# A change to a kernel

A Trainium2 kernel in raw Bass. Each change is traced through the code before it is run; then its result is given, and at the end why.

## The inputs

The reference program's inputs, by name, type and shape:

~~~text
x: float32 [16, 64, 256]
ctx_1024: float32 [16, 1601, 256]
L0_xattn_Wq: float32 [256, 1024]
L0_xattn_Wk: float32 [256, 1024]
L0_xattn_Wv: float32 [256, 1024]
L0_xattn_Wo: float32 [1024, 256]
L0_attn_qkv_w: float32 [768, 256]
L0_attn_qkv_b: float32 [768]
L0_attn_out_w: float32 [256, 256]
L0_attn_out_b: float32 [256]
L0_ffn_gate_w: float32 [8, 256]
L0_ffn_gate_bias: float32 [8]
L0_ffn_w1: float32 [8, 256, 256]
L0_ffn_w3: float32 [8, 256, 256]
L0_ffn_w2: float32 [8, 256, 256]
L0_ffn_sw1: float32 [512, 256]
L0_ffn_sw3: float32 [512, 256]
L0_ffn_sw2: float32 [256, 512]
~~~

## The kernel

This version passes the check below. Parts that the changes do not touch are left out, as marked.

~~~python
from contextlib import ExitStack
import numpy as np
import concourse.bass as bass
from concourse import mybir
ALU = mybir.AluOpType
ACT = mybir.ActivationFunctionType
AX = mybir.AxisListType
F32 = mybir.dt.float32
F32R = mybir.dt.float32r
P = 128
NB, T, D, S = 16, 64, 256, 1601
H, DH = 16, 64
KT = D // P
TOK = NB * T
NT = TOK // P
NU = 2 * NB
NC = -(-S // P)
CW = [P] * (NC - 1) + [S - (NC - 1) * P]
SP = 1602
HQ = 8 * T
LAG = 3
NP_, NH_ = 4, 4
BANK = [0, 1, 2] * 4 + [1]
BANK_AGO = [4, 2, 4] + [3] * 9 + [2]
PIECES = [(0, 384), (384, 384), (768, 384), (1152, SP - 1152)]
PV_GROUPS = [(0, 3), (3, 3), (6, 3), (9, 3), (12, 1)]
SCALE = DH ** -0.5
EPS = 1e-5
H2, DH2 = 16, 16
SCALE2 = DH2 ** -0.5
NE, NSH, INTER = 8, 2, 256
NX = NE + NSH
BIG = 1e30
def cross_attention(nc, x, ctxT, ctx, Wq, WkT, Wv, Wo, ident_d, ident, x1, stats, mv, lnt):
    with ExitStack() as stack:
        def sb(name, shape, dt=F32):
            return stack.enter_context(nc.sbuf_tensor(name, shape, dt))
        def sem(name):
            return stack.enter_context(nc.semaphore(name))
        sT = sb("sT", [P, NC, HQ])
        pex = sb("pex", [P, NP_, HQ])
        pT_hi = sb("pT_hi", [P, NH_, HQ], F32R)
        pT_lo = sb("pT_lo", [P, NH_, HQ], F32R)
        ctx_raw = sb("ctx_raw", [P, 7, D])
        ctx_hi = sb("ctx_hi", [P, NC, D], F32R)
        ctx_lo = sb("ctx_lo", [P, NC, D], F32R)
        ctxT_raw = sb("ctxT_raw", [P, KT, PIECES[2][1] + PIECES[3][1]])
        ctxT_hi = sb("ctxT_hi", [P, KT, SP], F32R)
# ... lines 49 to 59 left out
        cmax = sb("cmax", [P, 4])
        acc = sb("acc", [P, HQ])
        rinv = sb("rinv", [P, 4 * T])
        pcT = sb("pcT", [P, KT, HQ])
        attT = sb("attT", [P, H // 2, 2, T])
        ones = sb("ones", [P, T])
        ps_s = stack.enter_context(nc.psum_tensor("ps_s", [P, 3, 512], F32))
        ps_o = stack.enter_context(nc.psum_tensor("ps_o", [P, KT, 512], F32))
        ps_c = stack.enter_context(nc.psum_tensor("ps_m", [P, 512], F32))
        ps_x = stack.enter_context(nc.psum_tensor("ps_x", [P, 512], F32))
        ps_y = stack.enter_context(nc.psum_tensor("ps_y", [P, 512], F32))
        x_in = [sem("x_first_in"), sem("x_rest_in")]
        wq_in = [sem(f"wq_in{h}") for h in range(2)]
        wk_in = [sem(f"wk_in{h}") for h in range(2)]
        ident_in = sem("ident_in")
        wvo_in = sem("wvo_in")
        ctxT_in = [sem(f"ctxT_in{j}") for j in range(4)]
        ctx_in = [sem(f"ctx_in{g}") for g in range(5)]
        pad_set = sem("pad_set")
        ln_chain = sem("ln_chain")
        ln_var = sem("ln_var")
        ln_root = sem("ln_root")
        xn_ready = sem("xn_ready")
        xt_ps = sem("xt_ps")
        xT_ready = sem("xT_ready")
        q_ps = sem("q_ps")
        qx_ready = sem("qx_ready")
        qy_ready = sem("qy_ready")
        qk_ps = sem("qk_ps")
        qk_hi_ready = sem("qk_hi_ready")
        qk_ready = sem("qk_ready")
        ctxT_hi_ready = sem("ctxT_hi_ready")
        ctxT_ready = sem("ctxT_ready")
        ctx_hi_ready = sem("ctx_hi_ready")
        ctx_ready = sem("ctx_ready")
        s_ps = sem("s_ps")
        s_ready = sem("s_ready")
        max_done = sem("max_done")
        maxT_ps = sem("maxT_ps")
        cmax_ready = sem("cmax_ready")
        cmax_ps = sem("cmax_ps")
        sub_done = sem("sub_done")
        exp_done = sem("exp_done")
        hi_done = sem("hi_done")
        lo_done = sem("lo_done")
        acc_done = sem("acc_done")
        sum_ps = sem("sum_ps")
        rinv_ready = sem("rinv_ready")
        pv_done = sem("pv_done")
        pc0_ready = sem("pc0_ready")
        pc1_ready = sem("pc1_ready")
        att_ps = sem("att_ps")
        att_ready = sem("att_ready")
        out_ps = sem("out_ps")
        out_ready = sem("out_ready")
        x1_stats_ready = sem("x1_stats_ready")
        def wait(eng, s, count):
            if not isinstance(count, int) or count > 0:
                eng.wait_ge(s, count)
        def over_slots(eng, slot):
            for u0 in range(2):
                for c in range(NC):
                    slot(0, u0, c)
            with eng.Fori(0, NU // 8 - 1) as i:
                for u0 in range(2, 10):
                    for c in range(NC):
                        slot(i * 2, u0, c)
            for u0 in range(NU - 6, NU + 2):
                for c in range(NC):
                    slot(0, u0, c)
        def scored(u0):
            return u0 < NU
        def weighed(u0):
            return 1 <= u0 <= NU
        def finished(u0):
            return u0 >= 2
        def next_q(u0):
            return u0 % 4 == 2 and u0 < NU - 2
        def next_qk(u0):
            return u0 % 4 in (0, 3) and u0 < NU - 1
        def qk_half(u0):
            return u0 % 4 != 3
        def has_out(u0):
            return u0 >= 5 and u0 % 4 == 1
        def keys(c):
            return slice(P * c, P * c + CW[c])
        def ctxT_place(j):
            return ctxT_raw[:, :, 384 * (j % 2):384 * (j % 2) + PIECES[j][1]]
        def ctx_place(g):
            c, n = PV_GROUPS[g]
            k = 6 if g == 4 else 3 * (g % 2)
            return ctx_raw[0:CW[c], k:k + n, :]
        def even_odd(a):
            return a[:, 0:4 * T], a[:, 4 * T:8 * T]
# ... lines 154 to 156 left out
        def _(sp):
            ctxT_v = ctxT.rearrange("b (t p) s -> b p t s", p=P)
            ctx_v = ctx[:, 0:(NC - 1) * P, :].rearrange("b (c p) d -> b p c d", p=P)
            def load_ctxT(b, j):
                k, w = PIECES[j][0], min(PIECES[j][1], S - PIECES[j][0])
                sp.dma_start(ctxT_place(j)[:, :, 0:w],
                             ctxT_v[bass.ds(b, 1), :, :, k:k + w].rearrange("b p t s -> p (b t) s")
                             ).then_inc(ctxT_in[j], 16)
            def load_ctx(b, g):
                c, n = PV_GROUPS[g]
                if c < NC - 1:
                    sp.dma_start(ctx_place(g), ctx_v[bass.ds(b, 1), :, c:c + n, :].rearrange("b p c d -> p (b c) d")
                                 ).then_inc(ctx_in[g], 16)
                else:
                    sp.dma_start(ctx_place(g), ctx[bass.ds(b, 1), P * c:S, :].rearrange("b p d -> p b d")
                                 ).then_inc(ctx_in[g], 16)
# ... lines 173 to 176 left out
            def load_wq(h):
                sp.dma_start(wq[:, :, 512 * h:512 * h + 512], Wq_v[:, :, 512 * h:512 * h + 512]).then_inc(wq_in[h], 16)
            def load_wkT(h):
                sp.dma_start(wkT[:, 4 * h:4 * h + 4, :], WkT_v[:, 4 * h:4 * h + 4, :]).then_inc(wk_in[h], 16)
# ... lines 181 to 186 left out
            sp.dma_start(x1[:, 1:NT, :], x_tiles[:, 1:NT, :]).then_inc(x_in[1], 16)
            for j in range(2, 4):
                sp.wait_ge(ctxT_ready, j - 1)
                load_ctxT(0, j)
            for g in (0, 1, 4):
                load_ctx(0, g)
            sp.dma_start(wv[:], Wv.rearrange("(t p) n -> p t n", p=P)).then_inc(wvo_in, 16)
            sp.dma_start(wo[:], Wo.rearrange("(t p) n -> p t n", p=P)).then_inc(wvo_in, 16)
            for g in range(2, 4):
                sp.wait_ge(ctx_ready, g - 1)
                load_ctx(0, g)
            with sp.Fori(0, NB - 1) as b:
                for j in range(4):
                    sp.wait_ge(ctxT_ready, b * 4 + (j + 3))
                    load_ctxT(b + 1, j)
                for g in (0, 1, 4, 2, 3):
                    sp.wait_ge(ctx_ready, b * 5 + {0: 3, 1: 4, 4: 5, 2: 6, 3: 7}[g])
                    load_ctx(b + 1, g)
        @block.gpsimd
        def _(pool):
            pool.memset(ctxT_place(3)[:, :, S - SP:], 0.0).then_inc(pad_set, 1)
            pool.memset(ones[:], 1.0).then_inc(pad_set, 1)
            def split_ctxT(b, j):
                k, w = PIECES[j]
                pool.wait_ge(ctxT_hi_ready, b * 4 + j + 1)
                pool.tensor_tensor(ctxT_lo[:, :, k:k + w], ctxT_place(j),
                                   ctxT_hi[:, :, k:k + w].bitcast(F32), ALU.subtract).then_inc(ctxT_ready, 1)
            def split_ctx(b, g):
                c, n = PV_GROUPS[g]
                w = CW[c]
                pool.wait_ge(ctx_hi_ready, b * 5 + g + 1)
                pool.tensor_tensor(ctx_lo[0:w, c:c + n, :], ctx_place(g),
                                   ctx_hi[0:w, c:c + n, :].bitcast(F32), ALU.subtract).then_inc(ctx_ready, 1)
            for j in range(4):
                split_ctxT(0, j)
            def slot(i, u0, c):
                if u0 % 2 == 0 and 2 <= u0 < NU and c == 0:
                    split_ctxT(i * 2 + u0 // 2, 3)
                if u0 % 2 == 0 and u0 < NU and c in (6, 9, 12):
                    split_ctx(i * 2 + u0 // 2, c // 3 - 2)
                if u0 % 2 == 1 and u0 < NU and c in (2, 4):
                    split_ctx(i * 2 + u0 // 2, c // 2 + 2)
                if u0 % 2 == 1 and u0 < NU - 1 and c in (3, 6, 9):
                    split_ctxT(i * 2 + (u0 + 1) // 2, c // 3 - 1)
                if weighed(u0):
                    w = CW[c]
                    m0, m = NC * (u0 - 1) + c, i * (4 * NC) + (NC * (u0 - 1) + c)
                    pool.wait_ge(hi_done, m + 1)
                    pool.tensor_tensor(pT_lo[0:w, m0 % NH_, :], pex[0:w, m0 % NP_, :],
                                       pT_hi[0:w, m0 % NH_, :].bitcast(F32), ALU.subtract).then_inc(lo_done, 1)
            over_slots(pool, slot)
        @block.scalar
        def _(act):
            def roots(k, tiles):
                act.wait_ge(ln_var, k + 1)
                act.activation(lnt[:, 1, tiles], lnt[:, 0, tiles], ACT.Sqrt).then_inc(ln_root, 1)
            def split_ctxT(b, j):
                k, w = PIECES[j]
                act.wait_ge(ctxT_in[j], b * 16 + 16)
                act.activation(ctxT_hi[:, :, k:k + w], ctxT_place(j), ACT.Copy).then_inc(ctxT_hi_ready, 1)
            def split_ctx(b, g):
                c, n = PV_GROUPS[g]
                w = CW[c]
                act.wait_ge(ctx_in[g], b * 16 + 16)
                act.activation(ctx_hi[0:w, c:c + n, :], ctx_place(g), ACT.Copy).then_inc(ctx_hi_ready, 1)
            def take_xT(k):
                act.wait_ge(xt_ps, k + 1)
                act.activation(xT[:].rearrange("p t q -> p (t q)"), ps_x[:, 0:KT * P], ACT.Copy).then_inc(xT_ready, 1)
            def take_q(k, ps):
                act.wait_ge(q_ps, k * 2 + 2)
                act.activation(qT[:, 4:8, :].rearrange("p m q -> p (m q)"), ps[:], ACT.Copy).then_inc(qy_ready, 1)
            def take_qk(k, g, t, pss):
                act.wait_ge(qk_ps, k * 4 + (2 * g + t + 1))
                for o, ps in enumerate(pss):
                    act.activation(qk_hi[:, g, t, :, 4 * T * o:4 * T * o + 4 * T],
                                   ps[:].rearrange("p (b q) -> p b q", b=2), ACT.Copy, scale=SCALE
                                   ).then_inc(qk_hi_ready, 1)
            roots(0, slice(0, 1))
# ... lines 265 to 273 left out
            def slot(i, u0, c):
                n, n0, w = i * (4 * NC) + (NC * u0 + c), NC * u0 + c, CW[c]
                m, m0 = i * (4 * NC) + (NC * (u0 - 1) + c), NC * (u0 - 1) + c
                if next_qk(u0) and c in (8, 11):
                    take_qk(i + (u0 + 1) // 4, qk_half(u0), c // 11, (ps_x, ps_y))
                if finished(u0) and c == 2:
                    act.wait_ge(pv_done, i * (4 * NC) + NC * (u0 - 1))
                    act.activation(pcT[:, 0, :], ps_o[:, 0, :], ACT.Copy).then_inc(pc0_ready, 1)
                if scored(u0):
                    if c == 0:
                        act.wait_ge(s_ps, n + 1)
                    else:
                        act.wait_ge(max_done, i * 48 + (12 * u0 + c))
                    if weighed(u0):
                        act.wait_ge(sub_done, m + 1)
                    act.activation(sT[0:w, c, :], ps_s[0:w, BANK[c], :], ACT.Copy).then_inc(s_ready, 1)
                if weighed(u0):
                    act.wait_ge(sub_done, m + 1)
                    act.activation(pex[0:w, m0 % NP_, :], pex[0:w, m0 % NP_, :], ACT.Exp).then_inc(exp_done, 1)
                    act.wait_ge(exp_done, m + 1)
                    wait(act, pv_done, m + 1 - NH_)
                    act.activation(pT_hi[0:w, m0 % NH_, :], pex[0:w, m0 % NP_, :], ACT.Copy).then_inc(hi_done, 1)
                if u0 % 2 == 0 and 2 <= u0 < NU and c == 0:
                    act.wait_ge(s_ps, n)
                    split_ctxT(i * 2 + u0 // 2, 3)
                if u0 % 2 == 0 and u0 < NU and c in (6, 9, 12):
                    g = c // 3 - 2
                    wait(act, pv_done, i * (4 * NC) + (NC * (u0 - 1) + sum(PV_GROUPS[g])))
                    split_ctx(i * 2 + u0 // 2, g)
                if u0 % 2 == 1 and u0 < NU and c in (2, 4):
                    g = c // 2 + 2
                    wait(act, pv_done, i * (4 * NC) + (NC * (u0 - 2) + sum(PV_GROUPS[g])))
                    split_ctx(i * 2 + u0 // 2, g)
                if u0 % 2 == 1 and u0 < NU - 1 and c in (3, 6, 9):
                    act.wait_ge(s_ps, n)
                    split_ctxT(i * 2 + (u0 + 1) // 2, c // 3 - 1)
                if next_q(u0) and c == 6:
                    take_xT(i + (u0 + 2) // 4)
                if next_q(u0) and c == 8:
                    take_q(i + (u0 + 2) // 4, ps_y)
                if u0 == 0 and c == 1:
                    roots(1, slice(1, NT))
                if u0 == NU + 1 and c == 1:
                    roots(2, slice(0, NT - 1))
            over_slots(act, slot)
        @block.vector
        def _(dve):
            chain = [0]
            def link(ins):
                chain[0] += 1
                ins.then_inc(ln_chain, 1)
                dve.wait_ge(ln_chain, chain[0])
            def variances(k, tiles):
                dve.wait_ge(x_in[k], 16)
                for n in tiles:
                    last = dve.bn_stats(stats[:, n, :], x1[:, n, :])
                link(last)
                means(tiles)
            def means(tiles):
                cols = slice(tiles[0], tiles[-1] + 1)
                for n in tiles:
                    last = dve.bn_aggr(mv[:, n, :], stats[:, n, :])
                link(last)
                dve.tensor_scalar(lnt[:, 0, cols], mv[:, cols, 1], EPS, None, ALU.add).then_inc(ln_var, 1)
            def inverse_roots(k, tiles):
                cols = slice(tiles[0], tiles[-1] + 1)
                dve.wait_ge(ln_var, k + 1)
                dve.wait_ge(ln_root, k + 1)
                link(dve.reciprocal(lnt[:, 2, cols], lnt[:, 1, cols]))
                link(dve.tensor_tensor(lnt[:, 3, cols], lnt[:, 0, cols], lnt[:, 2, cols], ALU.mult))
                link(dve.tensor_tensor(lnt[:, 4, cols], lnt[:, 3, cols], lnt[:, 1, cols], ALU.add))
                link(dve.tensor_scalar(lnt[:, 5, cols], lnt[:, 4, cols], 0.5, None, ALU.mult))
                link(dve.reciprocal(lnt[:, 2, cols], lnt[:, 5, cols]))
            def normalise(k):
                at = slice(0, 1) if isinstance(k, int) and k == 0 else bass.ds(k, 1)
                dve.tensor_scalar(xn[:].unsqueeze(1), x1[:, at, :], mv[:, at, 0:1].rearrange("p n o -> p (n o)"),
                                  lnt[:, 2, at], ALU.subtract, ALU.mult).then_inc(xn_ready, 1)
            def take_q(k):
                dve.wait_ge(q_ps, k * 2 + 1)
                dve.tensor_copy(qT[:, 0:4, :].rearrange("p m q -> p (m q)"), ps_x[:]).then_inc(qx_ready, 1)
            def take_qk(k, g, t, pss):
                for o, ps in enumerate(pss):
                    dve.wait_ge(qk_hi_ready, k * 8 + (4 * g + 2 * t + o + 1))
                    at = slice(4 * T * o, 4 * T * o + 4 * T)
                    dve.scalar_tensor_tensor(qk_lo[:, g, t, :, at], ps[:].rearrange("p (b q) -> p b q", b=2), SCALE,
                                             qk_hi[:, g, t, :, at].bitcast(F32), ALU.mult, ALU.subtract
                                             ).then_inc(qk_ready, 1)
            variances(0, range(1))
            inverse_roots(0, range(1))
            normalise(0)
            take_q(0)
            take_qk(0, 0, 0, (ps_x, ps_y))
            take_qk(0, 0, 1, (ps_o[:, 0, :], ps_o[:, 1, :]))
            def slot(i, u0, c):
                n, n0, w = i * (4 * NC) + (NC * u0 + c), NC * u0 + c, CW[c]
                m, m0 = i * (4 * NC) + (NC * (u0 - 1) + c), NC * (u0 - 1) + c
                def accumulate(v0, k):
                    wk, at, at0 = CW[k], i * (4 * NC) + (NC * v0 + k), NC * v0 + k
                    dve.wait_ge(exp_done, at + 1)
                    p = pex[0:wk, at0 % NP_, :]
                    if k == 1:
                        wait(dve, sum_ps, i * 4 + v0)
                        q = pex[0:wk, (at0 - 1) % NP_, :]
                    else:
                        dve.wait_ge(acc_done, i * 48 + (12 * v0 + k - 1))
                        q = acc[0:wk, :]
                    dve.tensor_tensor(acc[0:wk, :], q, p, ALU.add).then_inc(acc_done, 1)
                if next_qk(u0) and c in (8, 11):
                    take_qk(i + (u0 + 1) // 4, qk_half(u0), c // 11, (ps_x, ps_y))
                if c == 0 and weighed(u0):
                    dve.wait_ge(maxT_ps, i * 4 + u0)
                    dve.tensor_reduce(cmax[:], ps_c[:].rearrange("p (j q) -> p j q", j=4), AX.X, ALU.max
                                      ).then_inc(cmax_ready, 1)
                if c < 2 and finished(u0):
                    accumulate(u0 - 2, NC - 2 + c)
                if u0 == NU + 1 and c == 1:
                    dve.wait_ge(x1_stats_ready, NT - 1)
                    means(range(NT - 1))
                    inverse_roots(2, range(NT - 1))
                if finished(u0) and c == 2:
                    dve.wait_ge(pv_done, i * (4 * NC) + NC * (u0 - 1))
                    dve.tensor_copy(pcT[:, 1, :], ps_o[:, 1, :]).then_inc(pc1_ready, 1)
                if weighed(u0):
                    if c == 0:
                        dve.wait_ge(cmax_ps, i * 4 + u0)
                    dve.wait_ge(s_ready, m + 1)
                    wait(dve, lo_done, m + 1 - NP_)
                    if c >= NP_:
                        dve.wait_ge(acc_done, i * 48 + (12 * (u0 - 1) + max(c - NP_, 1)))
                    elif finished(u0):
                        dve.wait_ge(acc_done, i * 48 + (12 * (u0 - 2) + (NC - NP_ + c)))
                    dve.tensor_tensor(pex[0:w, m0 % NP_, :], sT[0:w, c, :], ps_c[0:w, :], ALU.subtract
                                      ).then_inc(sub_done, 1)
                if scored(u0) and c >= 1:
                    dve.wait_ge(s_ps, n + 1)
                    if c == 1:
                        dve.wait_ge(s_ready, n)
                        wait(dve, maxT_ps, i * 4 + u0)
                        before = sT[0:w, 0, :]
                    else:
                        dve.wait_ge(max_done, i * 48 + (12 * u0 + c - 1))
                        before = smax[0:w, :]
                    dve.tensor_tensor(smax[0:w, :], ps_s[0:w, BANK[c], :], before, ALU.max).then_inc(max_done, 1)
                if weighed(u0) and c >= 3:
                    accumulate(u0 - 1, c - 2)
                if finished(u0) and c == 4:
                    dve.wait_ge(sum_ps, i * 4 + (u0 - 1))
                    wait(dve, att_ready, i * 4 + (u0 - 2))
                    dve.reciprocal(rinv[:], ps_x[:, 0:4 * T]).then_inc(rinv_ready, 1)
                if next_q(u0) and c == 2:
                    normalise(i + (u0 + 2) // 4)
                if finished(u0) and c == 5:
                    dve.wait_ge(att_ps, i * 4 + (u0 - 1))
                    wait(dve, out_ps, i + (u0 - 2) // 4)
                    dve.wait_ge(rinv_ready, i * 4 + (u0 - 1))
                    dve.tensor_tensor(attT[:, 4 * (u0 % 2):4 * (u0 % 2) + 4, (u0 - 2) // 2 % 2, :],
                                      ps_y[:, 0:4 * T].rearrange("p (m q) -> p m q", m=4),
                                      rinv[:].rearrange("p (m q) -> p m q", m=4), ALU.mult).then_inc(att_ready, 1)
                if has_out(u0) and c == 8:
                    tile = bass.ds(i + (u0 - 5) // 4, 1)
                    dve.wait_ge(out_ps, i + (u0 - 1) // 4)
                    dve.tensor_tensor(x1[:, tile, :], ps_y[:, 0:D].unsqueeze(1), x1[:, tile, :], ALU.add
                                      ).then_inc(out_ready, 1)
                    dve.wait_ge(out_ready, i + (u0 - 1) // 4)
                    dve.bn_stats(stats[:, tile, :], x1[:, tile, :]).then_inc(x1_stats_ready, 1)
                if next_q(u0) and c == 8:
                    take_q(i + (u0 + 2) // 4)
                if u0 == 0 and c == 1:
                    variances(1, range(1, NT))
                if u0 == 0 and c == 3:
                    inverse_roots(1, range(1, NT))
            over_slots(dve, slot)
        @block.tensor
        def _(pe):
            def transpose_x(k):
                pe.wait_ge(xn_ready, k + 1)
                for t in range(KT):
                    last = pe.transpose(ps_x[:, P * t:P * t + P], xn[:, P * t:P * t + P], ident[:])
                last.then_inc(xt_ps, 1)
            def make_q(ps, h):
                for m in range(4 * h, 4 * h + 4):
                    for t in range(KT):
                        last = pe.matmul(ps[:, P * (m % 4):P * (m % 4) + P], wq[:, t, P * m:P * m + P], xT[:, t, :],
                                         start=t == 0, stop=t == KT - 1)
                last.then_inc(q_ps, 1)
            def make_qk(g, t, pss):
                for m in range(4):
                    for o, ps in enumerate(pss):
                        half = slice(DH * o, DH * o + DH)
                        last = pe.matmul(ps[:].rearrange("p (b m q) -> p b m q", b=2, m=4)[:, :, m, :],
                                         wkT[half, 4 * g + m, P * t:P * t + P], qT[half, 4 * g + m, :], start=True,
                                         stop=True)
                last.then_inc(qk_ps, 1)
            pe.wait_ge(ident_in, 16)
            transpose_x(0)
            pe.wait_ge(wq_in[0], 16)
            pe.wait_ge(xT_ready, 1)
            make_q(ps_x, 0)
            pe.wait_ge(wk_in[0], 16)
            pe.wait_ge(qx_ready, 1)
            make_qk(0, 0, (ps_x, ps_y))
            make_qk(0, 1, (ps_o[:, 0, :], ps_o[:, 1, :]))
            pe.wait_ge(wq_in[1], 16)
            make_q(ps_c, 1)
            def slot(i, u0, c):
                n, n0 = i * (4 * NC) + (NC * u0 + c), NC * u0 + c
                def scores():
                    if c == 0 and u0 % 4 < 2:
                        pe.wait_ge(qk_ready, i * 8 + (8 * (u0 // 4) + 4 * (u0 % 2) + 4))
                    if u0 % 2 == 0 and c in (0, 3, 6, 9):
                        pe.wait_ge(ctxT_ready, i * 8 + (2 * u0 + c // 3 + 1))
                    wait(pe, s_ready, n + 1 - BANK_AGO[c])
                    w = CW[c]
                    for t in range(KT):
                        parts = [(ctxT_hi, qk_hi), (ctxT_lo, qk_hi), (ctxT_hi, qk_lo)]
                        for k, (a, b) in enumerate(parts):
                            last = pe.matmul(ps_s[0:w, BANK[c], :], a[:, t, keys(c)], b[:, u0 % 2, t, u0 // 2 % 2, :],
                                             start=t == 0 and k == 0, stop=t == KT - 1 and k == 2)
                    last.then_inc(s_ps, 1)
                def weigh(v0, k):
                    at, at0, w = i * (4 * NC) + (NC * v0 + k), NC * v0 + k, CW[k]
                    if v0 % 2 == 0 and (k % 3 == 0):
                        pe.wait_ge(ctx_ready, i * 10 + (5 * (v0 // 2) + k // 3 + 1))
                    pe.wait_ge(lo_done, at + 1)
                    for t in range(KT):
                        if k == 0:
                            wait(pe, (pc0_ready, pc1_ready)[t], i * 4 + v0)
                        parts = [(ctx_hi, pT_hi), (ctx_lo, pT_hi), (ctx_hi, pT_lo)]
                        for o, (a, b) in enumerate(parts):
                            last = pe.matmul(ps_o[:, t, :], a[0:w, k, P * t:P * t + P], b[0:w, at0 % NH_, :],
                                             start=k == 0 and o == 0, stop=k == NC - 1 and o == 2)
                    last.then_inc(pv_done, 1)
                if scored(u0):
                    scores()
                if weighed(u0) and c == 0:
                    v0 = u0 - 1
                    pe.wait_ge(max_done, i * 48 + (12 * v0 + 12))
                    wait(pe, sub_done, i * (4 * NC) + NC * v0)
                    for j in range(4):
                        last = pe.transpose(ps_c[:, P * j:P * j + P], smax[:, P * j:P * j + P], ident[:])
                    last.then_inc(maxT_ps, 1)
                if finished(u0) and c < LAG - 1:
                    weigh(u0 - 2, NC - LAG + c)
                if finished(u0) and c == 1:
                    weigh(u0 - 2, NC - 1)
                if weighed(u0) and c == 0:
                    pe.wait_ge(cmax_ready, i * 4 + u0)
                    for j in range(4):
                        last = pe.transpose(ps_c[:, P * j:P * j + P], cmax[:, j:j + 1].to_broadcast([P, P]), ident[:])
                    last.then_inc(cmax_ps, 1)
                if finished(u0) and c == 3:
                    pe.wait_ge(acc_done, i * 48 + (12 * (u0 - 2) + 12))
                    for o, cols in enumerate(even_odd(acc)):
                        last = pe.matmul(ps_x[T * o:T * o + T, 0:4 * T], ones[:], cols, start=True, stop=True)
                    last.then_inc(sum_ps, 1)
                if finished(u0) and c == 3:
                    if u0 == 2:
                        pe.wait_ge(wvo_in, 32)
# ... lines 532 to 540 left out
                    last.then_inc(att_ps, 1)
                if weighed(u0) and c >= LAG:
                    weigh(u0 - 1, c - LAG)
                if next_q(u0) and c == 5:
                    pe.wait_ge(rinv_ready, i * 4 + (u0 - 1))
                    transpose_x(i + (u0 + 2) // 4)
                if finished(u0) and c == 7:
                    pe.wait_ge(att_ready, i * 4 + (u0 - 1))
                if has_out(u0) and c == 7:
# ... lines 550 to 557 left out
                if next_qk(u0) and c in (7, 10):
                    k = u0 // 4 + u0 % 4 // 3
                    if c == 10:
                        pe.wait_ge(qk_ready, i * 8 + (8 * k + 4 * qk_half(u0) + 2))
                    elif u0 % 4 == 3:
                        pe.wait_ge(qx_ready, i + (k + 1))
                        pe.wait_ge(qy_ready, i + (k + 1))
                    if c == 7 and finished(u0):
                        pe.wait_ge(rinv_ready, i * 4 + (u0 - 1))
                    elif c == 7:
                        pe.wait_ge(qk_ready, 2)
                        pe.wait_ge(qy_ready, 1)
# ... lines 570 to 572 left out
def self_attention_and_experts(nc, x1, stats, mv, lnt, alibi_d, WqkT, bqk, WV, bV, WoT, bo, gateT, gate_bias,
                               experts, ident, rank_d, diag_d, out):
    with ExitStack() as stack:
        def sb(name, shape, dt=F32):
            return stack.enter_context(nc.sbuf_tensor(name, shape, dt))
        def sem(name):
            return stack.enter_context(nc.semaphore(name))
# ... lines 580 to 616 left out
        ps_a = stack.enter_context(nc.psum_tensor("ps_a", [P, 4, 512], F32))
        ps_b = stack.enter_context(nc.psum_tensor("ps_b", [P, 2, 512], F32))
        ps_c = stack.enter_context(nc.psum_tensor("ps_c", [P, 2, 512], F32))
# ... lines 620 to 671 left out
        ones_set = sem("ones_set")
        def wait(eng, s, count):
            if not isinstance(count, int) or count > 0:
                eng.wait_ge(s, count)
        block = stack.enter_context(nc.Block())
        def ps_qk(n):
            return ps_a[:, n, :] if n < 4 else ps_c[:, n % 2, :]
        def kd_copy(o, j, h):
            return kd[:, o, j, 512 * h:512 * h + 512]
# ... lines 681 to 708 left out
        @block.gpsimd
        def _(pool):
            pool.memset(gates[:, :, NE:NX], 1.0).then_inc(ones_set, 1)
            pool.wait_ge(xn_ready, NT // 2)
            pool.memset(vd[:], 0.0).then_inc(zeros_set, 1)
            pool.wait_ge(bout_in, 16)
            for n in range(NT):
                pool.tensor_tensor(x1b[:, n, :], x1[:, n, :], bout[:], ALU.add).then_inc(x1b_ready, 1)
            def normalise(i):
                pool.wait_ge(pinv_ready, i + 1)
                pool.tensor_tensor(pr[:, i % 3], pr[:, i % 3], pinv[:, i % 3, :].unsqueeze(2).to_broadcast([P, 16, T]),
                                   ALU.mult).then_inc(p_ready, 1)
            def expert_weights(i, e):
                pool.wait_ge(ewh_ready, i * 2 + (e + 1))
                pool.tensor_tensor(w_lo[:, e % 2], w_raw[:, e % 2], w_hi[:, e % 2].bitcast(F32), ALU.subtract
                                   ).then_inc(ew_ready, 1)
            def split_xnT(m):
                t, cols = m % 2, slice(512 * (m // 2), 512 * (m // 2) + 512)
                pool.wait_ge(xnT_hi_ready, m + 1)
                pool.tensor_tensor(xnT_lo[:, t, cols], xnT[:, t, cols], xnT_hi[:, t, cols].bitcast(F32),
                                   ALU.subtract).then_inc(xnT_lo_ready, 1)
            def shift(i):
                pool.wait_ge(pmax_ready, i + 1)
                pool.tensor_tensor(pr[:, i % 3], pr[:, i % 3], pmax[:, i % 3, :].unsqueeze(2).to_broadcast([P, 16, T]),
                                   ALU.subtract).then_inc(shifted, 1)
            expert_weights(0, 0)
            shift(0)
# ... lines 736 to 742 left out
            expert_weights(0, 1)
            with pool.Fori(1, NX // 2) as i:
                for e in range(2):
                    expert_weights(i, e)
        @block.scalar
        def _(act):
            def roots(n, cols):
                act.wait_ge(var_ready, n + 1)
                act.activation(lnt[:, 1, cols], lnt[:, 0, cols], ACT.Sqrt).then_inc(root_ready, 1)
            roots(0, slice(NT - 1, NT))
            def take_xnT(h, ps):
                act.wait_ge(xnT_ps, 2 * h + 2)
                act.activation(xnT[:, 1, 512 * h:512 * h + 512], ps, ACT.Copy).then_inc(xnT_act_ready, 1)
            def take_q(h, o):
                act.wait_ge(qk_ps, 4 * h + o + 1)
                act.activation(qT[:, o, 512 * h:512 * h + 512], ps_qk(4 * h + o), ACT.Identity, bias=bqk_s[:, o:o + 1]
                               ).then_inc(qT_ready, 1)
            def take_k(h, o):
                act.wait_ge(qk_ps, 4 * h + 2 + o + 1)
                for j in range(4):
                    act.activation(kd_copy(o, j, h), ps_qk(4 * h + 2 + o), ACT.Identity, bias=kbias[:, o, j:j + 1],
                                   scale=diag[:, j:j + 1]).then_inc(kd_act_ready, 1)
            def values(n):
                act.wait_ge(v_ps, n + 1)
                for o in range(2):
                    half = slice(T * o, T * o + T)
                    act.activation(vd[half, 4 * n:4 * n + 4, :, DH2 * o:DH2 * o + DH2].rearrange("p b x c -> p (b x) c"),
                                   ps_b[half, n % 2, :].rearrange("p (x c) -> p x c", c=DH2), ACT.Copy
                                   ).then_inc(vd_ready, 1)
# ... lines 772 to 778 left out
            def split_xnT(m):
                t, cols = m % 2, slice(512 * (m // 2), 512 * (m // 2) + 512)
                act.wait_ge(xnT_ready, 2 + m + 1)
                act.activation(xnT_hi[:, t, cols], xnT[:, t, cols], ACT.Copy).then_inc(xnT_hi_ready, 1)
            def split_weights(i, e):
                act.wait_ge(ew_in[e % 2], i * 16 + 16 * (e // 2 + 1))
                wait(act, ey_ps, i * 16 + 8 * (e - 1))
                act.activation(w_hi[:, e % 2], w_raw[:, e % 2], ACT.Copy).then_inc(ewh_ready, 1)
            def exp(i):
                act.wait_ge(shifted, i + 1)
                act.activation(pr[:, i % 3], pr[:, i % 3], ACT.Exp).then_inc(p_exp, 1)
            def take_oT(i):
                act.wait_ge(o_ps, i + 1)
                for t in range(KT):
                    act.activation(oT[:, i % 2, t, :], ps_c[:, i % 2, P * t:P * t + P], ACT.Identity,
                                   bias=bv[:, t:t + 1]).then_inc(oT_ready, 1)
            def take_prT(i):
                for w in range(2):
                    act.wait_ge(prT_ps, 2 * i + w + 1)
                    act.activation(prT[:, i % 2, 4 * w:4 * w + 4, :].rearrange("p m q -> p (m q)"), ps_b[:, w, :],
                                   ACT.Copy).then_inc(prT_ready, 1)
# ... lines 800 to 822 left out
            def silu(i, e, h, m):
                act.wait_ge(ab2_ps, i * 8 + (4 * e + 2 * h + m + 1))
                act.activation(act_a[:, m, :], ps_a[:, 2 * m, :], ACT.Silu).then_inc(silu_ready, 1)
            def split_hidden(i, e, h, m):
                act.wait_ge(hid_ready, i * 8 + (4 * e + 2 * h + m + 1))
                act.activation(hid_hi[:, h, m, :], hid[:, m, :], ACT.Copy).then_inc(hid_hi_ready, 1)
            def hidden(i, e, h):
                wait(act, ey_ps, i * 16 + (8 * (e - 1) + 4 * h + 4))
                for m in range(KT):
                    silu(i, e, h, m)
                    split_hidden(i, e, h, m)
            def two_experts(i, last):
                for e in range(2):
                    if isinstance(i, int) and i == 0 and e == 0:
# ... lines 837 to 843 left out
                        act.activation(gt[:, 1], gt[:, 0], ACT.Exp).then_inc(gl_exp, 1)
                    else:
                        hidden(i, e, 0)
                    if not (last and e == 1):
# ... lines 848 to 854 left out
        def _(dve):
            chain = [0]
            def link(ins):
                chain[0] += 1
                ins.then_inc(chain_s, 1)
                dve.wait_ge(chain_s, chain[0])
            def variances(tiles):
                for n in tiles:
                    last = dve.bn_aggr(mv[:, n, :], stats[:, n, :])
                link(last)
                cols = slice(tiles[0], tiles[-1] + 1)
                dve.tensor_scalar(lnt[:, 0, cols], mv[:, cols, 1], EPS, None, ALU.add).then_inc(var_ready, 1)
            def inverse_roots(k, tiles):
                cols = slice(tiles[0], tiles[-1] + 1)
                dve.wait_ge(var_ready, k + 1)
                dve.wait_ge(root_ready, k + 1)
                link(dve.reciprocal(lnt[:, 2, cols], lnt[:, 1, cols]))
                link(dve.tensor_tensor(lnt[:, 3, cols], lnt[:, 0, cols], lnt[:, 2, cols], ALU.mult))
                link(dve.tensor_tensor(lnt[:, 4, cols], lnt[:, 3, cols], lnt[:, 1, cols], ALU.add))
                link(dve.tensor_scalar(lnt[:, 5, cols], lnt[:, 4, cols], 0.5, None, ALU.mult))
                link(dve.reciprocal(lnt[:, 2, cols], lnt[:, 5, cols]))
            def normalise(rows, tiles):
                for n in tiles:
                    dve.tensor_scalar(xn[:, n, :], rows[:, n, :], mv[:, n, 0:1], lnt[:, 2, n:n + 1],
                                      ALU.subtract, ALU.mult).then_inc(xn_ready, 1)
            def take_xnT(k, h, ps):
                for t in range(KT):
                    dve.wait_ge(xnT_ps, 4 * k + 2 * h + t + 1)
                    dve.tensor_copy(xnT[:, t, 512 * h:512 * h + 512], ps[:, t, :]).then_inc(xnT_ready, 1)
            def take_xnT0(h, ps):
                dve.wait_ge(xnT_ps, 2 * h + 1)
                dve.tensor_copy(xnT[:, 0, 512 * h:512 * h + 512], ps).then_inc(xnT_ready, 1)
# ... lines 887 to 895 left out
            def take_k(h, o):
                dve.wait_ge(kbias_ready, 1)
                dve.wait_ge(qk_ps, 4 * h + 2 + o + 1)
                for j in range(4):
                    dve.tensor_scalar(kd_copy(o, j, h), ps_qk(4 * h + 2 + o), diag[:, j:j + 1], kbias[:, o, j:j + 1], ALU.mult,
                                      ALU.add).then_inc(kd_dve_ready, 1)
            def scores(i):
                s = pr[:, i % 3]
                dve.wait_ge(sc_ps, i + 1)
                if i == 0:
                    dve.wait_ge(wv_in, 64)
                if i >= 3:
                    dve.wait_ge(prT_ps, 2 * (i - 2))
                dve.scalar_tensor_tensor(s.rearrange("p h k -> p (h k)"),
                                         ps_a[:, 2 * (i % 2):2 * (i % 2) + 2, :].rearrange("p w c -> p (w c)"),
                                         SCALE2, alibi[:], ALU.mult, ALU.add).then_inc(sc_ready, 1)
                dve.wait_ge(sc_ready, i + 1)
                dve.tensor_reduce(pmax[:, i % 3, :], s, AX.X, ALU.max).then_inc(pmax_ready, 1)
            def sums(i):
                dve.wait_ge(p_exp, i + 1)
                dve.tensor_reduce(psum_r[:, i % 3, :], pr[:, i % 3], AX.X, ALU.add).then_inc(psum_ready, 1)
                dve.wait_ge(psum_ready, i + 1)
                dve.reciprocal(pinv[:, i % 3, :], psum_r[:, i % 3, :]).then_inc(pinv_ready, 1)
            def residual(i):
                dve.wait_ge(x1b_ready, i + 1)
                dve.wait_ge(y_ps, i + 1)
                dve.tensor_tensor(x2[:, i, :], ps_c[:, i % 2, D:2 * D], x1b[:, i, :], ALU.add).then_inc(x2_ready, 1)
                dve.wait_ge(x2_ready, i + 1)
                dve.bn_stats(stats[:, i, :], x2[:, i, :]).then_inc(x2_stats_ready, 1)
# ... lines 925 to 948 left out
            def hidden_unit(i, e, h, m):
                unit = i * 8 + (4 * e + 2 * h + m)
                dve.wait_ge(silu_ready, unit + 1)
                dve.tensor_tensor(hid[:, m, :], act_a[:, m, :], ps_a[:, 2 * m + 1, :], ALU.mult
                                  ).then_inc(hid_ready, 1)
                dve.wait_ge(hid_hi_ready, unit + 1)
                dve.tensor_tensor(hid_lo[:, h, m, :], hid[:, m, :], hid_hi[:, h, m, :].bitcast(F32),
                                  ALU.subtract).then_inc(hid_lo_ready, 1)
            hidden_unit(0, 0, 0, 0)
            take_xnT(1, 1, ps_b)
            hidden_unit(0, 0, 0, 1)
            def over_e(a):
                return a.unsqueeze(2).to_broadcast([P, NT, NE])
            def over_n(a):
                return a.unsqueeze(1).to_broadcast([P, NT, NE])
            dve.wait_ge(gl_ps, 1)
            logits = ps_c[:, 0, 0:NT * NE].rearrange("p (n e) -> p n e", n=NT)
            link(dve.tensor_reduce(gr[:, 0, :], logits, AX.X, ALU.max))
            dve.tensor_tensor(gt[:, 0], logits, over_e(gr[:, 0, :]), ALU.subtract).then_inc(gl_shifted, 1)
            dve.wait_ge(gl_exp, 1)
            link(dve.tensor_reduce(gr[:, 1, :], gt[:, 1], AX.X, ALU.add))
            link(dve.reciprocal(gr[:, 2, :], gr[:, 1, :]))
            link(dve.tensor_tensor(gt[:, 2], gt[:, 1], over_e(gr[:, 2, :]), ALU.mult))
            dve.wait_ge(wrest_in, 64)
            link(dve.tensor_tensor(gt[:, 3], gt[:, 2], over_n(gb[:]), ALU.add))
            for k in range(2):
                biased, chosen = gt[:, 3], gt[:, 6 + k]
# ... lines 976 to 980 left out
                if k == 0:
                    link(dve.scalar_tensor_tensor(biased, chosen, -BIG, biased, ALU.mult, ALU.add))
            link(dve.tensor_tensor(gt[:, 4], gt[:, 6], gt[:, 7], ALU.add))
            link(dve.tensor_tensor(gates[:, :, 0:NE], gt[:, 4], gt[:, 2], ALU.mult))
            def hidden(i, e, h):
                for m in range(KT):
                    hidden_unit(i, e, h, m)
            def accumulate(i, e, h):
                for n in range(4):
                    tile = 4 * h + n
                    dve.wait_ge(ey_ps, i * 16 + (8 * e + tile + 1))
                    wait(dve, acc_ready, i * 16 + (8 * e + tile + 1 - NT))
                    y = (ps_b, ps_c)[n // 2][:, n % 2, 0:D]
                    g = gates[:, tile, bass.ds(i * 2 + e, 1)]
                    dve.scalar_tensor_tensor(x2[:, tile, :], y, g, x2[:, tile, :], ALU.mult, ALU.add
                                             ).then_inc(acc_ready, 1)
            dve.wait_ge(ones_set, 1)
            hidden(0, 0, 1)
            accumulate(0, 0, 0)
            hidden(0, 1, 0)
            accumulate(0, 0, 1)
            hidden(0, 1, 1)
            accumulate(0, 1, 0)
            with dve.Fori(1, NX // 2) as i:
                hidden(i, 0, 0)
                accumulate(i - 1, 1, 1)
                hidden(i, 0, 1)
                accumulate(i, 0, 0)
                hidden(i, 1, 0)
                accumulate(i, 0, 1)
                hidden(i, 1, 1)
                accumulate(i, 1, 0)
            accumulate(NX // 2 - 1, 1, 1)
        @block.tensor
        def _(pe):
            def transpose_xn(k, h, ps):
                for t in range(KT):
                    for n in range(4):
                        pe.wait_ge(xn_ready, NT * k + 4 * h + n + 1)
                        last = pe.transpose(ps[:, t, P * n:P * n + P], xn[:, 4 * h + n, P * t:P * t + P], ident[:])
                    last.then_inc(xnT_ps, 1)
            transpose_xn(0, 0, ps_a[:, 0:2])
            def make_qk(n):
                for t in range(KT):
                    last = pe.matmul(ps_qk(n), wqk[:, t, P * (n % 4):P * (n % 4) + P],
                                     xnT[:, t, 512 * (n // 4):512 * (n // 4) + 512], start=t == 0, stop=t == KT - 1)
                last.then_inc(qk_ps, 1)
# ... lines 1028 to 1033 left out
            def make_v(n):
                if n >= 2:
                    pe.wait_ge(vd_ready, 2 * (n - 1))
                for b in range(4 * n, 4 * n + 4):
                    for o in range(2):
                        for t in range(KT):
                            last = pe.matmul(ps_b[T * o:T * o + T, n % 2, P * (b % 4):P * (b % 4) + P],
                                             xnT[:, t, T * b:T * b + T], wvs[:, t, P * o:P * o + P],
                                             start=t == 0, stop=t == KT - 1)
                last.then_inc(v_ps, 1)
            def scores(i):
                if i < 2:
                    pe.wait_ge(qT_ready, 2)
                    pe.wait_ge(kd_act_ready, 4)
                    pe.wait_ge(kd_dve_ready, 4)
                else:
                    pe.wait_ge(sc_ready, i - 1)
                if i == NT // 2:
# ... lines 1052 to 1062 left out
            def transpose_probs(i):
                pe.wait_ge(p_ready, i + 1)
                if i >= 1:
                    pe.wait_ge(prT_ready, 2 * i)
                else:
                    pe.wait_ge(vd_ready, 8)
                for w in range(2):
                    for m in range(4):
                        h = 8 * w + 2 * m
                        last = pe.transpose(ps_b[:, w, P * m:P * m + P],
                                            pr[:, i % 3, h:h + 2, :].rearrange("p h k -> p (h k)"), ident[:])
                    last.then_inc(prT_ps, 1)
            def multiply_v(i):
                pe.wait_ge(vd_ready, 2 * (i // 2) + 2)
                if i >= 2:
                    pe.wait_ge(x2_ready, i - 1)
                elif i == 0:
                    pe.wait_ge(kd_act_ready, 8)
                    pe.wait_ge(kd_dve_ready, 8)
# ... lines 1082 to 1089 left out
            def project(i):
                pe.wait_ge(oT_ready, 2 * i + 2)
                for t in range(KT):
                    last = pe.matmul(ps_c[:, i % 2, D:2 * D], oT[:, i % 2, t, :], woT[:, t, :], start=t == 0,
                                     stop=t == KT - 1)
                last.then_inc(y_ps, 1)
# ... lines 1096 to 1122 left out
            def router(tiles):
                for n in tiles:
                    for t in range(KT):
                        last = pe.matmul(ps_c[:, 0, NE * n:NE * n + NE], xnT[:, t, P * n:P * n + P], gw[:, t, :],
                                         start=t == 0, stop=t == KT - 1)
                return last
            def hidden(i, e, h):
                if h == 0:
                    pe.wait_ge(ew_ready, i * 2 + (e + 1))
                for m in range(KT):
                    unit = i * 8 + (4 * e + 2 * h + m)
                    wait(pe, hid_ready, unit - 1)
                    for k in range(2):
                        for t in range(KT):
# ... lines 1137 to 1142 left out
            def outputs(i, e, h):
                unit = i * 8 + (4 * e + 2 * h)
                pe.wait_ge(hid_lo_ready, unit + 2)
                for n in range(4):
                    tile = 4 * h + n
                    wait(pe, acc_ready, i * 16 + (8 * e + tile + 1 - 4))
                    for t in range(KT):
                        parts = [(hid_hi, w_hi), (hid_lo, w_hi), (hid_hi, w_lo)]
# ... lines 1151 to 1180 left out
def program(nc, x, ctxT, ctx, Wq, WkT, Wv, Wo, alibi, WqkT, bqk, WV, bV, WoT, bo, gateT, gate_bias,
            experts, ident, rank, diag, out):
    with ExitStack() as stack:
        x1 = stack.enter_context(nc.sbuf_tensor("x1", [P, NT, D], F32))
        ident_s = stack.enter_context(nc.sbuf_tensor("ident", [P, P], F32))
        stats = stack.enter_context(nc.sbuf_tensor("stats", [P, NT, 6], F32))
        mv = stack.enter_context(nc.sbuf_tensor("mv", [P, NT, 2], F32))
        lnt = stack.enter_context(nc.sbuf_tensor("lnt", [P, 6, NT], F32))
        cross_attention(nc, x, ctxT, ctx, Wq, WkT, Wv, Wo, ident, ident_s, x1, stats, mv, lnt)
        self_attention_and_experts(nc, x1, stats, mv, lnt, alibi, WqkT, bqk, WV, bV, WoT, bo, gateT, gate_bias,
                                   experts, ident_s, rank, diag, out)
def layouts(v):
    qkv = v["L0_attn_qkv_w"].reshape(H2, 3 * DH2, D)
    qkv_b = v["L0_attn_qkv_b"].reshape(H2, 3 * DH2)
    def even_odd(a):
        return a.reshape(2, 4, 2, *a.shape[1:]).transpose(2, 0, 1, *range(3, a.ndim + 2))
# ... lines 1197 to 1200 left out
    return {
# ... lines 1202 to 1225 left out
        "diag": np.tile(np.repeat(np.eye(4, dtype=np.float32), DH2, axis=0), (2, 1)),
    }
def kernel(**inputs):
# ... lines 1229 to 1234 left out
    for name, a in layouts({k: _np.asarray(v) for k, v in inputs.items()}).items():
        a = _np.ascontiguousarray(a)
        arrays[f"in_{name}_dram"] = a
        args[name] = nc.dram_tensor(f"in_{name}_dram", a.shape, _mybir.dt.from_np(a.dtype), kind="ExternalInput").ap()
    out = nc.dram_tensor("out_0_dram", (TOK, D), _mybir.dt.float32, kind="ExternalOutput").ap()
# ... lines 1240 to 1243 left out
~~~

## The check

Each version is built for the chip and then run in the instruction-level simulator with its race detector on. The run must end, and the outputs must be finite and agree with the reference within bounds. A version can fail by a data race, a semaphore race, a deadlock, NaN or inf, wrong values, a read of memory that it has not written, or a refusal by the build. The simulator fills memory that was never written with NaN and refuses most reads of bytes that still belong to an earlier tile.

## Change 1, to the kernel above

~~~diff
--- before.py
+++ after.py
@@ -217,6 +217,16 @@
                 pool.wait_ge(ctx_hi_ready, b * 5 + g + 1)
                 pool.tensor_tensor(ctx_lo[0:w, c:c + n, :], ctx_place(g),
                                    ctx_hi[0:w, c:c + n, :].bitcast(F32), ALU.subtract).then_inc(ctx_ready, 1)
+            def accumulate(k):
+                at, w = NC * (NU - 1) + k, CW[k]
+                pool.wait_ge(exp_done, at + 1)
+                if k == 1:
+                    pool.wait_ge(sum_ps, NU - 1)
+                    q = pex[0:w, (at - 1) % NP_, :]
+                else:
+                    pool.wait_ge(acc_done, 12 * (NU - 1) + k - 1)
+                    q = acc[0:w, :]
+                pool.tensor_tensor(acc[0:w, :], q, pex[0:w, at % NP_, :], ALU.add).then_inc(acc_done, 1)
             for j in range(4):
                 split_ctxT(0, j)
             def slot(i, u0, c):
@@ -228,7 +238,11 @@
                     split_ctx(i * 2 + u0 // 2, c // 2 + 2)
                 if u0 % 2 == 1 and u0 < NU - 1 and c in (3, 6, 9):
                     split_ctxT(i * 2 + (u0 + 1) // 2, c // 3 - 1)
-                if weighed(u0):
+                if u0 == NU and c >= 3:
+                    accumulate(c - 2)
+                if u0 == NU + 1 and c < 2:
+                    accumulate(NC - 2 + c)
+                if weighed(u0) and u0 < NU:
                     w = CW[c]
                     m0, m = NC * (u0 - 1) + c, i * (4 * NC) + (NC * (u0 - 1) + c)
                     pool.wait_ge(hi_done, m + 1)
@@ -384,8 +398,15 @@
                     dve.wait_ge(maxT_ps, i * 4 + u0)
                     dve.tensor_reduce(cmax[:], ps_c[:].rearrange("p (j q) -> p j q", j=4), AX.X, ALU.max
                                       ).then_inc(cmax_ready, 1)
-                if c < 2 and finished(u0):
+                def low_half(k):
+                    at, wk = NC * (NU - 1) + k, CW[k]
+                    dve.wait_ge(hi_done, at + 1)
+                    dve.tensor_tensor(pT_lo[0:wk, at % NH_, :], pex[0:wk, at % NP_, :],
+                                      pT_hi[0:wk, at % NH_, :].bitcast(F32), ALU.subtract).then_inc(lo_done, 1)
+                if c < 2 and finished(u0) and u0 <= NU:
                     accumulate(u0 - 2, NC - 2 + c)
+                if u0 == NU + 1 and c == 0:
+                    low_half(NC - 1)
                 if u0 == NU + 1 and c == 1:
                     dve.wait_ge(x1_stats_ready, NT - 1)
                     means(range(NT - 1))
@@ -414,7 +435,9 @@
                         dve.wait_ge(max_done, i * 48 + (12 * u0 + c - 1))
                         before = smax[0:w, :]
                     dve.tensor_tensor(smax[0:w, :], ps_s[0:w, BANK[c], :], before, ALU.max).then_inc(max_done, 1)
-                if weighed(u0) and c >= 3:
+                if u0 == NU and c >= 1:
+                    low_half(c - 1)
+                elif weighed(u0) and c >= 3:
                     accumulate(u0 - 1, c - 2)
                 if finished(u0) and c == 4:
                     dve.wait_ge(sum_ps, i * 4 + (u0 - 1))
~~~

### Trace

1. The hunks in order.
 - Pool gains `accumulate(k)`: reads `pex` and `acc`, writes `acc`, waits on `exp_done`, `sum_ps`, `acc_done`, increments `acc_done`.
 - Pool `slot`: calls it at u0 = 32 (c = 3..12, k = 1..10) and at u0 = 33 (c = 0, 1, k = 11, 12). Its `pT_lo` subtract now stops at u0 = 31.
 - Vector gains `low_half(k)`: reads `pex` and `pT_hi`, writes `pT_lo`, waits on `hi_done`, increments `lo_done`. Its `accumulate` at c < 2 stops at u0 = 32, and `low_half(12)` runs at u0 = 33, c = 0.
 - Vector at u0 = 32, c >= 1: `low_half(c - 1)`, which from c = 3 on replaces `accumulate(u0 - 1, c - 2)`.

2. Indices. NU = 32 and NC = 13, so unit 31 covers m = 403..415. The last loop of `over_slots` passes i = 0 with u0 = 26..33, so `at = NC * (NU - 1) + k` is absolute, as the printed m is. Vector runs `low_half` for k = 0..11 at u0 = 32 and k = 12 at u0 = 33. That is thirteen halves, and Pool runs twelve adds. Totals of `lo_done` (416) and `acc_done` (384) are unchanged.

3. Operands. `pex` and `acc` are SBUF float32, so Pool touches no PSUM. `pT_lo` is F32R and Vector writes it in the form Pool used. Both inputs of each new instruction start at partition 0, with w = 65 at k = 12. Nothing illegal shows here.

4. Does Pool overwrite `acc` while unit 30 still needs it? At k = 1, `pool.wait_ge(sum_ps, NU - 1)` asks for 31. TensorE gives the 31st increment at u0 = 32, c = 3, after `pe.wait_ge(acc_done, 372)`, and on completion of its reads of `acc`. So all Vector adds of units 0..30 are finished before Pool's first add. The same chain puts every Vector increment of `acc_done` ahead of Pool's first, so its two incrementing engines are ordered. Later adds wait for 373, 374 and so on, Pool's own completions, which also covers Pool's read after write across its cores.

5. Is `pex` overwritten before Pool has added it? The Vector subtract at u0 = 32, c = 4 (m = 407, slot 3) waits `acc_done` 372 + max(0, 1) = 373. That is Pool's k = 1, which reads the values of m = 403 and 404. At c = 12 it asks for 380, Pool's k = 8, m = 411, the same slot as m = 415. Closed by those waits.

6. Can this circle? Vector at c = 4 waits for Pool's k = 1, which waits for `exp_done` 405 and `sum_ps` 31. `sum_ps` 31 needs only `acc_done` 372, which Vector issued at c = 1. TensorE then reaches `weigh(31, 0)` at c = 3 and waits `lo_done` 404, from `low_half(0)` at c = 1. `low_half(4)` at c = 5 needs `hi_done` 408, for which ScalarE waits `pv_done` 404, that same `weigh(31, 0)`. At the end, `low_half(12)` needs `pv_done` 412, from `weigh(31, 8)` at c = 11. The sum at u0 = 33, c = 3 needs `acc_done` 384, Pool's twelfth add. No cycle in the printed lines; some of TensorE's attention lines are left out.

7. Now `lo_done`, which changes engine at m = 403. Pool makes increments 1..403, the last ones for m = 400, 401, 402 at u0 = 31, c = 10..12. Vector makes increments 404..416. Question: is Vector's first increment ordered after Pool's last?
 - `low_half(0)` at u0 = 32, c = 1 waits `hi_done` 404. ScalarE gives that after the exp of m = 403 and after `wait(act, pv_done, m + 1 - NH_)`, which is 400.
 - `pv_done` 400 means m = 399 was multiplied, which implies `lo_done` 400 only.

8. Other waits ahead of `low_half(0)` on Vector could close the gap.
 - At u0 = 32, c = 0, `cmax_ps` 32: TensorE runs `weigh(30, 10)` (m = 400, `lo_done` 401) before that transpose. This gives 401.
 - `accumulate(30, 11)` and `accumulate(30, 12)` wait `exp_done` 402 and 403, and Vector's own `acc_done`. Neither names Pool.
 - The subtract at c = 1 (m = 404) waits `lo_done` 404 + 1 - 4 = 401 and `acc_done` 360 + 10 = 370. Again 401.
 - The `pc1_ready` copy waits `pv_done` 403, but it sits at c = 2, after `low_half(0)`.
 So only Pool's m = 400 is known to be done.

9. Could ScalarE's chain cover m = 401 and 402? Its hi halves for 401 and 402 precede that of 403, but `hi_done` only permits Pool to begin. No ScalarE wait names `lo_done`, and its `pv_done` bound is 400. Pool's subtracts for m = 401 and 402 may therefore be pending when Vector issues `low_half(0)`. The Trainium skill puts a two-input elementwise instruction on GPSIMD at about half VectorE's speed, so a lag there is natural.

10. The waits affected: TensorE at u0 = 32, c = 1 runs `weigh(30, 11)` with `pe.wait_ge(lo_done, 402)`, then `weigh(30, 12)` with 403. With the count at 401, either Pool's m = 401 or Vector's m = 403 can bring it to 402. Then 403 may be reached with Pool's m = 402 still pending. The wait for 402 can be met by different increments, and in the bad order TensorE reads `pT_lo` slot 401 % 4 = 1 before Pool writes it. The Vector subtract at c = 2, waiting `lo_done` 402, inherits the doubt, as does `pv_done` 403.

11. Later halves: `low_half(1)` at c = 2 follows the `pv_done` 403 wait, so the hole is that first Vector increment against Pool's last two. `pT_lo` slot 3 itself is safe, since `pv_done` 400 frees m = 399.

12. Weighing. `acc`, `pex`, legality and progress hold. The fault is the handover of `lo_done`: increments from Pool (402, 403) and Vector (404) have no order between them, whatever the timing, while TensorE waits on exact counts in that range. The data race on `pT_lo` follows only if the order goes wrong, so the semaphore fault should be reported first. The forecast is a semaphore race on `lo_done`.

Verdict before the run: it fails with a semaphore race (chance of passing: 8 in 100).

### Result

The version failed with a semaphore race.

~~~text
SemaphoreRace: DVE (I-6320) increments semaphore 143:lo_done from 403 to 404 and is not ordered after PE (I-10462)'s wait for it >= 402, which can be met by Pool (I-1011) (incremented it to 402) and also by this update: on hardware the wait may pass after either.
~~~

## Trying a fix

Steps 7 to 10 of the trace found it: DVE's update from 403 to 404 is `low_half(0)`, PE's wait for 402 is `weigh(30, 11)`, and Pool's update to 402 is m = 401. Vector must await count 403, Pool's last, before its first increment.

~~~diff
--- before.py
+++ after.py
@@ -401,4 +401,6 @@
                 def low_half(k):
                     at, wk = NC * (NU - 1) + k, CW[k]
+                    if k == 0:
+                        dve.wait_ge(lo_done, at)
                     dve.wait_ge(hi_done, at + 1)
                     dve.tensor_tensor(pT_lo[0:wk, at % NH_, :], pex[0:wk, at % NP_, :],
~~~

Vector's increment to 404 then follows all 403 of Pool's, so it comes after every increment that TensorE's waits for 402 and 403 count. Pool's subtract of m = 402 needs `hi_done` 403, which needs `pv_done` 399 and earlier Vector work only, so the new wait closes no circle. The counts stay 416 and 384. The handover of `acc_done` is already ordered by `sum_ps` 31. The remaining risk lies in the left-out attention lines. Chance of passing: 93 in 100.

The patched version passed the check.

The run confirms that with `dve.wait_ge(lo_done, at)`, here 403, no second fault shows and the left-out attention lines close no circle; the patched version was not run on a chip. The patch cures the fault and keeps both moves. It gives up one overlap: `low_half(0)` beside Pool's last two subtracts, m = 401 and 402. In the forecast, "earlier Vector work only" is too narrow: `hi_done` 403 also needs ScalarE's own `exp_done` 403.

## Why change 1 failed

A wait for at least a count is safe from an increment that it did not count if that increment is ordered after the wait, or after the increments that the wait counted. Vector's first increment had neither order. Before the change Pool alone incremented `lo_done`, in its own order, so each count named one finished slot.

By the code a chip could be harmed: TensorE could read `pT_lo` slot 1 before Pool writes it, giving stale low halves. How often is not run.

The trace in hindsight. The forecast was right. Steps 7, 8 and 10 decided it, and the recount agrees with them. Step 6 partly rested on left-out TensorE attention lines; the passing run of the patched version, which keeps the moved adds and halves, settles that they do not deadlock there. The remark in step 9 that a Pool lag is natural is inference, not run. In step 6, "needs only" is too narrow: TensorE comes to the sum that gives `sum_ps` 31 only after its own waits at c = 1 for `lo_done` 402 and 403.

To carry over. When part of a counted stream moves to another engine but keeps its semaphore, check, for each wait that the new engine's increments could meet too early, that they are ordered after that wait or after the increments that it counts. Ordering the new engine's first increment after the old engine's last one is enough; a wait on an upstream semaphore does not by itself show either order.
